# A change to a kernel

A Trainium2 kernel in raw Bass. Each change is traced through the code before it is run; then its result is given, and at the end why.

## The inputs

From the reference program:

~~~python
kernel_name = 'mk_gnn_resnorm_d4_gnn_r8_49c298'
~~~

The reference program's inputs, by name, type and shape:

~~~text
x: float32 [12500, 32]
src: int32 [412500]
dst: int32 [412500]
edge_attr_32: float32 [412500, 32]
edge_weight: float32 [412500]
L1_gnn_eps: float32 [5]
L1_gnn_W1: float32 [5, 32, 32]
L1_gnn_b1: float32 [5, 32]
L1_gnn_W2: float32 [5, 32, 32]
L1_gnn_b2: float32 [5, 32]
L2_gnn_weight: float32 [32, 32]
L3_gnn_w_src: float32 [32]
L3_gnn_w_tgt: float32 [32]
L3_gnn_gate_bias: float32 [1]
~~~

## The kernel

This version passes the check below. Parts that the changes do not touch are left out, as marked.

~~~python
from contextlib import ExitStack
import concourse.bass as bass
from concourse import mybir
F32 = mybir.dt.float32
BF16 = mybir.dt.bfloat16
I32 = mybir.dt.int32
ALU = mybir.AluOpType
ACT = mybir.ActivationFunctionType
X = mybir.AxisListType.X
P = 128
D = 32
G = 62
EC = P * G
HB = 98
NP = HB * P
BG = 14
BPC = HB // BG
ROWS = P * HB
REC = D + 1
WIN = 256
YA = D + 1
BANK = 512
EPS = 1e-5
TILE = 125
QUAD = 4
FILLS = 16
RUN = 8
class Chunk:
    def __init__(self, turn, slot):
        self.turn, self.slot = turn, slot
        self.number = 2 * turn + slot
class Block:
    def __init__(self, turn, place):
        self.turn, self.place = turn, place
        self.number = 14 * turn + place
        self.chunk = 2 * turn + place // BPC
        self.par = place // BPC
        self.b = place % BPC
        self.slot = place % 2
        self.h0 = BG * self.b
    def ahead(self, k):
        return Block(self.turn + (self.place + k) // 14, (self.place + k) % 14)
def build_program(nc, x, src, dst, edge_attr, edge_weight, eps, w1, b1, w2, b2, w_lin, w_src, w_tgt,
                  gate_bias, out):
    N = x.shape[0]
    E = src.shape[0]
    L = eps.shape[0]
    NCH = -(-E // EC)
    TURNS = NCH // 2
    BLOCKS = NCH * BPC
    FULL = (NCH - 1) * EC
    LAST_P = (E - FULL) // G
    LAST_G = (E - FULL) % G
    NT = NP + 2 * P
    QUADS = E // (QUAD * TILE)
    TILES = QUAD * QUADS
    REST = N - (P - 1) * HB
    assert NCH % 2 == 0 and x.shape[1] == D and 0 < REST <= HB
    assert 96 <= LAST_P < P - 1 and LAST_G > 0 and E % (QUAD * TILE) == 0
    slot_dram = [nc.dram_tensor(f"slot_table{c}", (ROWS + EC, REC), F32, kind="Internal").ap() for c in range(NCH)]
    row_dram = nc.dram_tensor("row_table", (NCH, 2, HB, P), BF16, kind="Internal").ap()
    w_dram = nc.dram_tensor("slot_weight", (NCH, P, HB), F32, kind="Internal").ap()
    x2p_dram = nc.dram_tensor("x2_parts", (NT, 3 * D), BF16, kind="Internal").ap()
    bp_dram = nc.dram_tensor("target_parts", (NT, 4), BF16, kind="Internal").ap()
    t_dram = nc.dram_tensor("node_table", (NT, D), F32, kind="Internal").ap()
    y_dram = nc.dram_tensor("gated_table", (NT, D + 2), F32, kind="Internal").ap()
    z_dram = nc.dram_tensor("sum_table", (NT, REC), F32, kind="Internal").ap()
    with ExitStack() as ctx:
        def sb(name, shape, dt=F32, scope=ctx):
            return scope.enter_context(nc.sbuf_tensor(name, shape, dt))
        def sem(name):
            return ctx.enter_context(nc.semaphore(name))
        banks = ctx.enter_context(nc.psum_tensor("banks", [P, 8, BANK], F32))
# ... lines 74 to 77 left out
        part_col = sb("part_col", [P, 3])
        iota_d = sb("iota_d", [P, WIN, 2], BF16)
        iota_r = sb("iota_r", [P, P, 2], BF16)
        zeros = sb("zeros", [P, BG * REC // 2])
        eps_col = sb("eps_col", [P, 1])
# ... lines 83 to 95 left out
        dl = sb("dl", [P, NCH, G], BF16, sort)
        iota_h = sb("iota_h", [P, HB, 2], BF16, sort)
        spread = sb("spread", [NCH, 1], F32, sort)
        below = sb("below", [P, P], BF16, sort)
        band = sb("band", [P, 2 * P], BF16, sort)
        earlier = sb("earlier", [P, G, P], BF16, sort)
# ... lines 102 to 123 left out
        before = sb("before", [P, 2, 31, HB, 2], BF16, sort)
# ... lines 125 to 132 left out
        hot_t = sb("hot_t", [P, 2, BG * P], BF16, mid)
        hot_d = sb("hot_d", [P, 2, BG // 2, WIN, 2], BF16, mid)
        msg = sb("msg", [P, 2, BG, 3 * D], BF16, mid)
        total = sb("total", [P, 2, BG, D], F32, mid)
# ... lines 137 to 146 left out
        hot_td = sb("hot_td", [P, 2, 2, BG * P], BF16, late)
        hot_d3 = sb("hot_d3", [P, 2, BG // 2, WIN, 2], BF16, late)
        hot_s = hot_d3[:, :, :, 0:P, :]
        total3 = sb("total3", [P, 2, BG, D], F32, late)
# ... lines 151 to 182 left out
        class GeneralRoom:
            def __init__(self, words):
                at = [0]
                def take(n, dt=F32):
                    at[0] += n
                    piece = words[0:TILE, at[0] - n:at[0]]
                    return piece if dt is F32 else piece.bitcast(dt)
                self.ends = take(2 * QUAD, I32).rearrange("p (a j) -> p a j", a=2)
                self.attr = take(QUAD * D).rearrange("p (j f) -> p j f", f=D)
                self.weight = take(QUAD)
                self.got, self.got2 = take(D + 2), take(D + 2)
                self.key, self.dump, self.count, self.logit, self.moved = (take(1), take(1), take(1), take(1),
                                                                           take(1))
                self.target = take(1, I32)
                self.wide, self.same, self.lower = take(TILE), take(TILE), take(TILE)
                self.msg, self.totals = take(REC), take(REC)
        gen = GeneralRoom(agg)
        room01 = NodeRoom(lo_bc, hot_d)
        room23 = NodeRoom(dl_bc, hot_d3)
        rooms = (room01, room01, room23, room23)
        grid = banks[:, :, :].rearrange("p c n -> p (c n)")[:, 0:HB * D].rearrange("p (b f) -> p b f", f=D)
        groups = [range(h, min(h + 4, HB)) for h in range(0, HB, 4)]
        made, numbered, edges_in, x_in, cleared = (sem("made"), sem("numbered"), sem("edges_in"),
                                                   sem("x_in"), sem("cleared"))
        lows_made, lows_turned, base_made, base_spread, digits_made = (
            sem("lows_made"), sem("lows_turned"), sem("base_made"), sem("base_spread"), sem("digits_made"))
        hot_h_made, grouped, group_copied, prefixed, prefix_copied = (
            sem("hot_h_made"), sem("grouped"), sem("group_copied"), sem("prefixed"), sem("prefix_copied"))
        ranked, moved_made, moved_done, lodl_made, rows_turned, rows_copied = (
            sem("ranked"), sem("moved_made"), sem("moved_done"), sem("lodl_made"), sem("rows_turned"),
            sem("rows_copied"))
        rows_out = [sem(f"rows_out{s}") for s in (0, 1)]
        recs_in = [sem(f"recs_in{s}") for s in (0, 1)]
        slots_zeroed = [sem(f"slots_zeroed{s}") for s in (0, 1)]
        scattered = [sem(f"scattered{s}") for s in (0, 1)]
        staged = sem("staged")
        worst_made, worst_summed, flagged = sem("worst_made"), sem("worst_summed"), sem("flagged")
        hot_t_made = [sem(f"hot_t_made{q}") for q in range(4)]
        hot_d_made = [sem(f"hot_d_made{q}") for q in range(4)]
        gathered = [sem(f"gathered{q}") for q in range(4)]
# ... lines 223 to 262 left out
        def wait_alone(eng, semaphore, value):
            eng.wait_ge(semaphore, value)
            eng.sem_inc(passed, 1)
        def chunks(eng, first=0):
            with eng.Fori(first, TURNS - 1) as i:
                for slot in (0, 1):
                    yield Chunk(i, slot), False
            for slot in (0, 1):
                yield Chunk(TURNS - 1, slot), slot == 1
        def sweep(eng):
            with eng.Fori(0, TURNS - 1) as i:
                for place in range(14):
                    yield Block(i, place), 14
            for place in range(14):
                yield Block(TURNS - 1, place), 13 - place
        def straight():
            for n in range(BLOCKS):
                yield Block(n // 14, n % 14), BLOCKS - 1 - n
        def window_base(eng, entry):
            reg = eng.alloc_register(nc.get_next_instruction_name() + "_base")
            eng.load([reg], windows[0:1, bass.ds(entry, 1)])
            return eng.snap(reg, donate=True, min_val=0, max_val=NP)
        def fast_or_general(eng, fast, general):
            eng.wait_ge(flagged, 1)
            irregular = eng.value_load(flag[0:1, 0:1], min_val=0, max_val=1)
            with eng.If(irregular < 1):
                fast()
            with eng.Else():
                general()
        def node_view(table, cols):
            return table[0:NP, cols].rearrange("(l h) f -> l h f", h=HB)
        row = lambda v: v.rearrange("(a n) -> a n", a=1)
        last_layer = L - 1
        general_tables = (x, t_dram[0:N, :], t_dram[0:N, :], y_dram[0:N, :])
        block = ctx.enter_context(nc.Block())
        @block.sync
        def _(sp):
# ... lines 300 to 311 left out
            def zero_slots(c):
                sp.dma_start(slot_dram[c.number][0:ROWS, :].rearrange(
                    "(p r) q -> p (r q)", p=P).rearrange("p (a w) -> p a w", a=BG),
                    zeros[:, :].unsqueeze(1).to_broadcast([P, BG, BG * REC // 2])
                ).then_inc(slots_zeroed[c.slot], 16)
            def load_recs(c):
                sp.dma_start(recs[:, c.slot, :, 0:D],
                             edge_attr[bass.ds(c.number * EC, EC), :].rearrange("(p g) f -> p g f", g=G)
                             ).then_inc(recs_in[c.slot], 16)
                sp.dma_start(w_now[:, c.slot, :],
                             edge_weight[bass.ds(c.number * EC, EC)].rearrange("(p g) -> p g", g=G)
                             ).then_inc(recs_in[c.slot], 16)
# ... lines 324 to 350 left out
            for number in range(2, NCH):
# ... lines 352 to 354 left out
                if number < NCH - 1:
                    load_recs(c)
                else:
                    load_last_recs(c)
            sp.wait_ge(nodes_zeroed, 32)
            def load_params(layer):
                room = rooms[layer]
                if layer == 1:
                    sp.wait_ge(params_cleared[1], 2)
                    for q in range(4):
# ... lines 365 to 367 left out
                        sp.dma_start(room.b1_col[d, :], b1[last_layer, :].rearrange("(n a) -> n a", a=1)
                                     ).then_inc(params_in[1], 16)
                    sp.dma_start(room.b2_all, b2[last_layer:last_layer + 1, :].to_broadcast([P, D])
                                 ).then_inc(params_in[1], 16)
                    sp.dma_start(room.scale, row(eps)[:, last_layer:last_layer + 1].to_broadcast([P, 1])
                                 ).then_inc(params_in[1], 16)
                if layer == 2:
                    sp.wait_ge(params_cleared[2], 1)
                    for q in range(4):
                        d = slice(q * D, (q + 1) * D)
                        sp.dma_start(room.wt[d, 0, d], w_lin).then_inc(params_in[2], 16)
                    sp.dma_start(room.vec_src, row(w_src).to_broadcast([P, D])).then_inc(params_in[2], 16)
                    sp.dma_start(room.vec_tgt, row(w_tgt).to_broadcast([P, D])).then_inc(params_in[2], 16)
                    sp.dma_start(room.bias, row(gate_bias).to_broadcast([P, 1])).then_inc(params_in[2], 16)
            def store_out():
                sp.wait_ge(ready[3], 1)
                sp.dma_start(out[0:(P - 1) * HB, :].rearrange("(l h) f -> l h f", h=HB), xs[0:P - 1, :, :]
                             ).then_inc(stored[3], 16)
                sp.dma_start(out[(P - 1) * HB:N, :].rearrange("(l h) f -> l h f", h=REST), xs[P - 1:P, 0:REST, :]
                             ).then_inc(stored[3], 16)
                sp.wait_ge(stored[3], 32)
            def load_dl(blk):
                sp.dma_start(dl_bc[:, blk.b, :],
                             row_dram[bass.ds(blk.chunk, 1), 1, blk.h0:blk.h0 + BG, :]
                             .rearrange("c h r -> c (h r)").to_broadcast([P, BG * P])
                             ).then_inc(dl_in[blk.b], 16)
            def load_lo3(blk):
                sp.dma_start(lo_bc3[:, blk.b, :],
                             row_dram[bass.ds(blk.chunk, 1), 0, blk.h0:blk.h0 + BG, :]
                             .rearrange("c h r -> c (h r)").to_broadcast([P, BG * P])
                             ).then_inc(lo_in[blk.b], 16)
            def load_chunk(q, chunk, par):
                base = window_base(sp, chunk + 1)
                if q == 0:
                    sp.dma_start(x_win[:, par, :, :], x2p_dram[bass.ds(base, WIN), :].rearrange(
                        "(a p) f -> p a f", p=P)).then_inc(chunk_in[0][par], 16)
                    sp.dma_start(w_chunk[:, par, :], w_dram[bass.ds(chunk, 1), :, :].rearrange(
                        "c p h -> (c p) h")).then_inc(chunk_in[0][par], 16)
                else:
                    with nc.allow_non_contiguous_dma(reason="rows of four"):
                        sp.dma_start(b_win[:, par, :, :], bp_dram[bass.ds(base, WIN), :].rearrange(
                            "(a p) f -> p a f", p=P)).then_inc(chunk_in[1][par], 16)
            def fast():
# ... lines 411 to 444 left out
            def load_tiles(layer):
                if layer == 0:
                    sp.sem_inc(quads_done, 1)
                with sp.Fori(0, QUADS) as t:
                    sp.wait_ge(quads_done, t + (QUADS * layer + 1))
                    edges = lambda v: v[bass.ds(t * (QUAD * TILE), QUAD * TILE)].rearrange("(p j) -> p j", j=QUAD)
                    sp.dma_start(gen.ends[:, 0, :], edges(src)).then_inc(ends_in[layer], 16)
                    sp.dma_start(gen.ends[:, 1, :], edges(dst)).then_inc(ends_in[layer], 16)
# ... lines 453 to 457 left out
            def general():
                for layer in range(4):
                    sp.dma_start(z_dram.rearrange("(p a) q -> p a q", p=P),
                                 zeros[:, 0:REC].unsqueeze(1).to_broadcast([P, NT // P, REC])).then_inc(z_zeroed, 16)
                    load_tiles(layer)
                    sp.wait_ge(tiles_done, layer + 1)
                    sp.dma_start(rooms[layer].hs, node_view(z_dram, slice(0, D))).then_inc(z_back, 16)
                    if layer == 2:
                        with nc.allow_non_contiguous_dma(reason="one word per node"):
                            sp.dma_start(deg[:, :].unsqueeze(2), node_view(z_dram, slice(D, D + 1))
                                         ).then_inc(z_back, 16)
                    load_params(layer)
# ... lines 470 to 474 left out
                    if layer == 2:
                        sp.dma_start(node_view(y_dram, slice(0, D)), room23.hs).then_inc(stored[2], 16)
                        with nc.allow_non_contiguous_dma(reason="one word per node"):
                            sp.dma_start(node_view(y_dram, slice(D, D + 1)), room23.a.unsqueeze(2)
                                         ).then_inc(stored[2], 16)
                            sp.dma_start(node_view(y_dram, slice(D + 1, D + 2)), room23.b.unsqueeze(2)
                                         ).then_inc(stored[2], 16)
                        sp.wait_ge(stored[2], 48)
# ... lines 483 to 485 left out
        def _(pool):
# ... lines 487 to 497 left out
            for tile, pattern, base, mult in (
                    (part_col[:, 0:1], [[0, 1]], 0, 1), (part_col[:, 1:2], [[0, 1]], 1, 1),
                    (part_col[:, 2:3], [[0, 1]], 1 + P, 1), (iota_h[:, :, :], [[1, HB], [0, 2]], 0, 0),
                    (iota_r[:, :, :], [[1, P], [0, 2]], 0, 0), (iota_d[:, :, :], [[1, WIN], [0, 2]], 1, 0), (edge_no[:, :], [[1, G]], 0, G)):
                pool.iota(tile, pattern=pattern, base=base, channel_multiplier=mult,
                          allow_small_or_imprecise_dtypes=True).then_inc(numbered, 1)
# ... lines 504 to 516 left out
            for number in range(NCH):
                scatter_chunk(Chunk(number // 2, number % 2), 4 if number == NCH - 1 else 2)
            for slot in (0, 1):
                pool.wait_ge(scattered[slot], 16 * G * TURNS)
            def fast():
                pool.wait_ge(flagged, 1)
            def general():
# ... lines 524 to 527 left out
                for layer in range(4):
                    table = general_tables[layer]
                    cols = table.shape[1]
                    half, past = layer // 2, 16 * QUADS * (layer % 2)
                    if layer:
                        pool.wait_ge(stored[layer - 1], 48 if layer == 3 else 16)
                    pool.wait_ge(z_zeroed, 16 * (layer + 1))
                    with pool.Fori(0, QUADS) as t:
                        wait_alone(pool, ends_in[layer], 32 * t + 32)
                        for j in range(QUAD):
                            near = 1 if layer == 2 else 0
                            pool.indirect_dma_start(
                                out=gen.got[:, 0:cols], out_offset=None, in_=table,
                                in_offset=bass.IndirectOffsetOnAxis(ap=gen.ends[:, near, j:j + 1], axis=0)
                            ).then_inc(rows_got[half][j], 16)
                            if layer == 3:
                                pool.indirect_dma_start(
# ... lines 545 to 548 left out
                            pool.indirect_dma_start(
                                out=z_dram, out_offset=bass.IndirectOffsetOnAxis(ap=gen.target, axis=0),
                                in_=gen.totals, in_offset=None, compute_op=ALU.add).then_inc(tile_out[half][j], 16)
                            wait_alone(pool, tile_out[half][j], 16 * t + (past + 16))
                        pool.sem_inc(quads_done, 1)
                    pool.sem_inc(tiles_done, 1)
            fast_or_general(pool, fast, general)
        across = lambda v: v.unsqueeze(2).to_broadcast([P, HB, D])
        along = lambda v: v.unsqueeze(1).to_broadcast([P, HB, D])
        @block.vector
        def _(dve):
            v = nc.vector
            v.memset(src_n[96:P, NCH - 1, :], 1 << 21)
            v.memset(zeros[:, :], 0.0)
            dve.drain().then_inc(cleared, 1)
            v.memset(xs[:, :, :], 0.0)
            v.memset(eps_col[:, :], EPS)
            v.memset(windows[:, :], NP)
            v.memset(most[:, :], 0.0)
            v.memset(band[:, :], 0.0)
            dve.drain().then_inc(cleared, 1)
            v.memset(band[:, P - 1:P], 1.0)
            dve.wait_ge(numbered, 10)
            v.tensor_copy(ident_bf[:, :], ident[:, :])
            v.tensor_tensor(stack[:, :], ident[:, 0:D], ident[:, D:2 * D], ALU.add)
            dve.drain()
            v.tensor_tensor(stack[:, :], stack[:, :], ident[:, 2 * D:3 * D], ALU.add)
            dve.wait_ge(edges_in, 16 * (7 + P - 1 - LAST_P))
            v.tensor_reduce(low[:, :], dst_n[:, :, :], X, ALU.min)
            v.tensor_reduce(high[:, :], dst_n[:, :, :], X, ALU.max)
            dve.drain().then_inc(lows_made, 1)
            v.tensor_scalar(digit[:, :, :], src_n[:, :, :], (1.0 + 2e-6) / HB, P - 0.7, ALU.mult, ALU.min)
            dve.drain()
            v.scalar_tensor_tensor(out=rest[:, :, :], in0=digit[:, :, :], scalar=-float(HB), in1=src_n[:, :, :],
                                   op0=ALU.mult, op1=ALU.add)
            dve.drain()
            v.tensor_scalar(under[:, :, :], rest[:, :, :], 0.0, None, ALU.is_lt)
            dve.drain()
            v.tensor_tensor(lo[:, :, :], digit[:, :, :], under[:, :, :], ALU.subtract)
            v.scalar_tensor_tensor(out=hi[:, :, :], in0=under[:, :, :], scalar=float(HB), in1=rest[:, :, :],
                                   op0=ALU.mult, op1=ALU.add)
            dve.wait_ge(lows_turned, 1)
            v.tensor_reduce(base_col[:, 0:1], banks[0:NCH, 1, 0:P], X, ALU.min)
            v.tensor_reduce(base_col[:, 1:2], banks[0:NCH, 2, 0:P], X, ALU.max)
            dve.drain()
            v.tensor_scalar(base_wide[:, :], ones[0:NCH, :], base_col[:, 0:1], None, ALU.mult)
            v.tensor_tensor(spread[:, :], base_col[:, 1:2], base_col[:, 0:1], ALU.subtract)
            dve.drain().then_inc(base_made, 1)
            v.tensor_scalar(spread[:, :], spread[:, :], WIN - 0.5, None, ALU.is_ge)
            dve.wait_ge(base_spread, 1)
            v.tensor_copy(base_all[:, :], banks[:, 3, 0:NCH])
            v.tensor_copy(windows[:, 1:1 + NCH], banks[0:1, 3, 0:NCH])
            dve.drain()
            v.scalar_tensor_tensor(out=dl[:, :, :], in0=dst_n[:, :, :], scalar=1.0,
                                   in1=base_all[:, :].unsqueeze(2).to_broadcast([P, NCH, G]),
                                   op0=ALU.add, op1=ALU.subtract)
            dve.drain()
            dve.sem_inc(before_used, 2)
            pairs = lambda tile, c: tile[:, bass.ds(c.number, 1), :].rearrange("p c (a t) -> p (c a) t", t=2)
            by_h = lambda t: t.unsqueeze(2).to_broadcast([P, 31, HB, 2])
            def make_hot_h(c):
                v.tensor_tensor(hot_h[:, c.slot], by_h(pairs(hi, c)),
                                iota_h[:, :, :].unsqueeze(1).to_broadcast([P, 31, HB, 2]), ALU.is_equal
                                ).then_inc(hot_h_made, 1)
            def rank_chunk(c):
                dve.wait_ge(prefix_copied, FILLS * c.number + FILLS + 4)
                mine = before[:, c.slot]
                v.tensor_tensor(mine, mine, hot_h[:, c.slot], ALU.mult)
                dve.wait_ge(moved_done, c.number + 1)
                v.tensor_tensor(moved[:, 0], hot_h[:, c.slot], by_h(pairs(lo, c)), ALU.mult)
                dve.drain()
                v.tensor_tensor(mine[:, :, 0:49, :], mine[:, :, 0:49, :], mine[:, :, 49:98, :], ALU.add)
                dve.drain()
                v.tensor_tensor(mine[:, :, 0:24, :], mine[:, :, 0:24, :], mine[:, :, 25:49, :], ALU.add)
                dve.drain()
                v.tensor_reduce(rank[:, :, :], mine[:, :, 0:25, :].rearrange("p a h t -> p a t h"), X, ALU.add)
                dve.drain().then_inc(before_used, 1)
                flat = rank[:, :, :].rearrange("p a t -> p (a t)")
                v.tensor_copy(rank_bf[:, :, :], rank[:, :, :])
                v.tensor_tensor(most[:, :], most[:, :], flat, ALU.max)
                v.scalar_tensor_tensor(out=spot[:, :], in0=flat, scalar=float(HB),
                                       in1=hi[:, bass.ds(c.number, 1), :].rearrange("p c g -> p (c g)"),
                                       op0=ALU.mult, op1=ALU.add)
                dve.drain()
                v.scalar_tensor_tensor(out=spill[:, :], in0=spot[:, :], scalar=float(ROWS), in1=edge_no[:, :],
                                       op0=ALU.is_ge, op1=ALU.mult)
                dve.drain()
                v.scalar_tensor_tensor(out=idx[:, bass.ds(c.number, 1), :].rearrange("p c g -> p (c g)"),
                                       in0=spot[:, :], scalar=float(ROWS), in1=spill[:, :], op0=ALU.min, op1=ALU.add
                                       ).then_inc(ranked, 1)
                v.tensor_tensor(hot_r[:, :, :, :], rank_bf[:, :, :].unsqueeze(2).to_broadcast([P, 31, P, 2]),
                                iota_r[:, :, :].unsqueeze(1).to_broadcast([P, 31, P, 2]), ALU.is_equal)
                v.tensor_tensor(moved[:, 1], hot_h[:, c.slot], by_h(pairs(dl, c)), ALU.mult)
                dve.drain().then_inc(moved_made, 1)
            make_hot_h(Chunk(0, 0))
            for c, last in chunks(dve):
                if not last:
                    make_hot_h(Chunk(c.turn + c.slot, 1 - c.slot))
                rank_chunk(c)
            v.tensor_reduce(worst[:, 0:1], most[:, :], X, ALU.max)
            dve.drain()
            v.tensor_scalar(worst[:, 0:1], worst[:, 0:1], P - 0.5, None, ALU.is_ge)
            dve.drain().then_inc(worst_made, 1)
            dve.wait_ge(worst_summed, 1)
            v.tensor_scalar(flag[:, 0:1], banks[0:1, 7, 0:1], 1.0, None, ALU.min)
            dve.drain().then_inc(flagged, 1)
            def split(parts_of, rest):
                for q in range(3):
                    v.tensor_copy(parts_of(q), rest)
                    dve.drain()
                    if q < 2:
                        v.tensor_tensor(rest, rest, parts_of(q), ALU.subtract)
                        dve.drain()
            def nodes(layer, sums, fast):
                room = rooms[layer]
                if layer == 1:
# ... lines 665 to 675 left out
                    for g, blocks in enumerate(groups):
                        dve.wait_ge(projected[1], g + 1)
                        n = len(blocks)
                        v.tensor_tensor(room.hs[:, blocks[0]:blocks[0] + n, :],
                                        room.b2_all.unsqueeze(1).to_broadcast([P, n, D]),
                                        banks[:, 4 + g % 4, 0:n * D].rearrange("p (b f) -> p b f", f=D), ALU.add
                                        ).then_inc(evacuated[1], 1)
# ... lines 683 to 725 left out
                if layer < 2 and fast:
# ... lines 727 to 729 left out
                    dve.drain()
                    split(lambda q: parts[:, :, q, :], room.hs)
                if layer == 2:
                    dve.wait_ge(params_in[2], 16 * 7)
# ... lines 734 to 742 left out
                    v.tensor_scalar(room.b, room.b, room.bias, None, ALU.add)
                    dve.drain()
                    if fast:
                        v.tensor_copy(room.b_left, room.b)
                        v.memset(room.b_parts, 0.0)
                        v.memset(agg3[:, :], 0.0)
                        dve.drain()
                        split(lambda q: parts3[:, :, q, 0:D], room.hs)
                        split(lambda q: parts3[:, :, q, D], room.a)
                        split(lambda q: room.b_parts[:, :, q], room.b_left)
                dve.drain().then_inc(ready[layer], 1)
            def make_hot_d(q, blk, hot):
                if q < 2:
                    dve.drain()
                dve.wait_ge(summed[q], blk.number + 1)
                half = BG // 2
                ids = lodl[:, bass.ds(blk.chunk, 1), HB + blk.h0:HB + blk.h0 + BG].rearrange(
                    "p c (a t) -> p (c a) t", t=2)
                v.tensor_tensor(hot[:, blk.slot], ids.unsqueeze(2).to_broadcast([P, half, WIN, 2]),
                                iota_d[:, :, :].unsqueeze(1).to_broadcast([P, half, WIN, 2]), ALU.is_equal
                                ).then_inc(hot_d_made[q], 1)
            def make_hot_t(q, blk):
                dve.drain()
                dve.wait_ge(lo_in[blk.b], 16 * blk.chunk + (16 + 16 * NCH * q))
                dve.wait_ge(gathered[q], blk.number + 1)
                v.tensor_scalar(hot_t[:, blk.slot, :], lo_bc[:, blk.b, :], part_col[:, 0:1], None, ALU.is_equal
                                ).then_inc(hot_t_made[q], 1)
            def make_hot_td(q, blk):
                dve.wait_ge(dl_in[blk.b], 16 * blk.chunk + (16 + 16 * NCH * (q - 2)))
                dve.wait_ge(gathered[q], blk.number + 1)
                for k in (0, 1):
                    v.tensor_scalar(hot_td[:, blk.slot, k, :], dl_bc[:, blk.b, :], part_col[:, 1 + k:2 + k], None,
                                    ALU.is_equal).then_inc(hot_t_made[q], 1)
            def add_sums(q, table, before_chunk, par, seen):
                dve.wait_ge(summed[q], seen)
                base = window_base(dve, before_chunk)
                dve.drain()
                nodes_of = table[0:3 * D, bass.ds(base, WIN)]
                v.tensor_tensor(nodes_of, nodes_of, banks[0:3 * D, 6 + par, 0:WIN], ALU.add).then_inc(added[q], 1)
            def start_sweep(q):
                if q != 2:
                    dve.sem_inc(added[q], 1)
            def sum_sources():
                start_sweep(0)
                first = Block(0, 0)
                make_hot_t(0, first)
                make_hot_t(0, first.ahead(1))
                for blk, more in sweep(dve):
                    if more >= 2:
                        make_hot_t(0, blk.ahead(2))
                    make_hot_d(0, blk, hot_d)
                    if blk.b == 1:
                        add_sums(0, agg, blk.chunk, 1 - blk.par, blk.number + 1)
                add_sums(0, agg, NCH, 1, BLOCKS + 2)
                dve.drain().then_inc(added[0], 1)
            def sum_edges():
                start_sweep(1)
                def take(blk):
                    dve.wait_ge(gathered[1], blk.number + 3)
                    dve.wait_ge(rec_back[blk.b], 16 * blk.chunk + 16)
                    v.tensor_tensor(total[:, blk.slot], banks[:, blk.slot, 0:BG * D].rearrange(
                        "p (g f) -> p g f", f=D), rec_in[:, blk.b, :, 0:D], ALU.add).then_inc(taken[1], 1)
                first = Block(0, 0)
                make_hot_t(1, first)
                make_hot_t(1, first.ahead(1))
                take(first)
                for blk, more in sweep(dve):
                    if more >= 1:
                        take(blk.ahead(1))
                    dve.wait_ge(first_made[1], blk.number + 1)
                    part = lambda q: msg[:, blk.slot, :, q * D:(q + 1) * D]
                    v.scalar_tensor_tensor(out=left[:, blk.slot], in0=total[:, blk.slot], scalar=0.0, in1=part(0),
                                           op0=ALU.max, op1=ALU.subtract).then_inc(rest_made[1], 1)
                    if more >= 2:
                        make_hot_t(1, blk.ahead(2))
                    make_hot_d(1, blk, hot_d)
                    if blk.b == 1:
                        add_sums(1, agg, blk.chunk, 1 - blk.par, blk.number + 1)
                    dve.wait_ge(second_made[1], blk.number + 1)
                    v.tensor_tensor(part(2), left[:, blk.slot], part(1), ALU.subtract).then_inc(msg_made[1], 1)
                add_sums(1, agg, NCH, 1, BLOCKS + 2)
                dve.drain().then_inc(added[1], 1)
            def sum_targets():
                def take(blk):
                    dve.wait_ge(gathered[2], blk.number + 3)
                    dve.wait_ge(chunk_in[0][blk.par], 32 * blk.turn + 32)
                    v.tensor_tensor(total3[:, blk.slot], banks[:, 7, 0:BG * D].rearrange("p (g f) -> p g f", f=D),
                                    w_chunk[:, blk.par, blk.h0:blk.h0 + BG].unsqueeze(2).to_broadcast([P, BG, D]),
                                    ALU.mult).then_inc(taken[2], 1)
                first = Block(0, 0)
# ... lines 833 to 853 left out
            def make_hot_s(blk):
                dve.wait_ge(summed[2], blk.number + 1)
                ids = lodl[:, bass.ds(blk.chunk, 1), blk.h0:blk.h0 + BG].rearrange("p c (a t) -> p (c a) t", t=2)
                v.tensor_tensor(hot_s[:, blk.slot], ids.unsqueeze(2).to_broadcast([P, BG // 2, P, 2]),
                                iota_r[:, :, :].unsqueeze(1).to_broadcast([P, BG // 2, P, 2]), ALU.is_equal
                                ).then_inc(hot_d_made[2], 1)
                v.tensor_scalar(msg_z[:, blk.slot, :, D],
                                lodl[:, bass.ds(blk.chunk, 1), HB + blk.h0:HB + blk.h0 + BG].rearrange(
                                    "p c g -> p (c g)"), 0.5, None, ALU.is_ge).then_inc(hot_d_made[2], 1)
            def sum_gated():
                start_sweep(3)
                def make_hots(blk):
                    dve.wait_ge(lo_in[blk.b], 16 * blk.chunk + (16 + 32 * NCH))
                    dve.wait_ge(gathered[3], blk.number + 1)
                    v.tensor_scalar(hot_t3[:, blk.slot, :], lo_bc3[:, blk.b, :], part_col[:, 0:1], None, ALU.is_equal
                                    ).then_inc(hot_t_made[3], 1)
                    make_hot_td(3, blk)
                def found(blk):
                    return banks[:, blk.slot, 0:BG * 36].rearrange("p (g f) -> p g f", f=36)
                def make_logits(blk):
                    dve.wait_ge(gathered[3], blk.number + 3)
                    v.tensor_reduce(logit[:, blk.slot, :], found(blk)[:, :, D:36], X, ALU.add
                                    ).then_inc(logits_made, 1)
                def take(blk):
                    dve.wait_ge(gated, blk.number + 1)
                    v.tensor_tensor(total3[:, blk.slot], found(blk)[:, :, 0:D],
                                    gate[:, blk.slot, :].unsqueeze(2).to_broadcast([P, BG, D]), ALU.mult
                                    ).then_inc(taken[3], 1)
                first = Block(0, 0)
# ... lines 883 to 889 left out
                for blk, more in sweep(dve):
                    if more >= 1:
                        take(blk.ahead(1))
                    dve.wait_ge(first_made[3], blk.number + 1)
                    part = lambda q: msg3[:, blk.slot, :, q * D:(q + 1) * D]
                    v.tensor_tensor(left3[:, blk.slot], total3[:, blk.slot], part(0), ALU.subtract
                                    ).then_inc(rest_made[3], 1)
# ... lines 897 to 907 left out
            def fast():
# ... lines 909 to 914 left out
                dve.drain()
                split(lambda q: parts[:, :, q, :], room01.hs)
                dve.drain().then_inc(parts_made, 1)
                sum_sources()
# ... lines 919 to 925 left out
            def general():
# ... lines 927 to 933 left out
                for layer in range(4):
                    half, past = layer // 2, 16 * QUADS * (layer % 2)
                    key = 0 if layer == 2 else 1
                    with dve.Fori(0, QUADS) as t:
                        for j in range(QUAD):
# ... lines 939 to 947 left out
                            dve.wait_ge(keys_turned, number + 1)
                            v.tensor_scalar(gen.same, banks[0:TILE, 0, 0:TILE], gen.key, None, ALU.is_equal)
                            dve.drain()
                            v.tensor_tensor(gen.wide, gen.same, gen.lower, ALU.mult)
# ... lines 952 to 956 left out
                            dve.drain()
                            dve.wait_ge(rows_got[half][j], 16 * t + (past + 16))
                            v.tensor_tensor(gen.target, gen.moved, gen.key, ALU.add)
                            if layer == 0:
# ... lines 961 to 990 left out
            def copy_prefixes(c):
                act.wait_ge(grouped, c.number + 1)
                s.copy(in_group[:, :], banks[:, 0, 0:HB]).then_inc(group_copied, 1)
                act.wait_ge(before_used, c.number + 1)
                for k in range(FILLS):
                    n = 2 if k < FILLS - 1 else 1
                    act.wait_ge(prefixed, FILLS * c.number + k + 1)
                    s.copy(before[:, c.slot, 2 * k:2 * k + n, :, :].rearrange("p a h t -> p a t h"),
                           banks[:, 1 + k % 4, 0:2 * n * HB].rearrange("p (a t h) -> p a t h", t=2, h=HB)
                           ).then_inc(prefix_copied, 1)
            def copy_moved(c):
                act.wait_ge(moved_done, c.number + 2)
                s.copy(lodl[:, bass.ds(c.number, 1), :].rearrange("p c h -> p (c h)"), banks[:, 5, 0:2 * HB]
                       ).then_inc(lodl_made, 1)
                act.wait_ge(rows_turned, c.number + 1)
                act.wait_ge(rows_out[c.slot], 16 * c.turn + 16)
                s.copy(rows_now[:, c.slot, :], banks[0:HB, 6, 0:2 * P]).then_inc(rows_copied, 1)
                act.wait_ge(rows_copied, c.number + 2)
                act.dma_start(row_dram[bass.ds(c.number, 1), :, :, :].rearrange("c q h r -> h (c q) r"),
                              rows_now[:, c.slot, :].rearrange("h (q r) -> h q r", q=2)
                              ).then_inc(rows_out[c.slot], 16)
# ... lines 1012 to 1018 left out
            def root(layer):
                act.wait_ge(centred[layer], 1)
                s.activation(stat[:, :], stat[:, :], ACT.Sqrt, bias=eps_col[:, :], scale=1.0 / D
                             ).then_inc(rooted[layer], 1)
            def nodes(layer):
                room = rooms[layer]
                def copy_rows(g):
                    act.wait_ge(inner_turned[layer], g + 1)
                    if layer == 2 and g >= 2:
                        act.wait_ge(projected[2], g - 1)
                    m = len(groups[g]) * D
                    s.copy(room.inner[0:m, g % 2, :], banks[0:m, g % 2, 0:P]).then_inc(inner_copied[layer], 1)
# ... lines 1031 to 1047 left out
            def load_lo(blk):
                act.dma_start(lo_bc[:, blk.b, :],
                              row_dram[bass.ds(blk.chunk, 1), 0, blk.h0:blk.h0 + BG, :]
                              .rearrange("c h r -> c (h r)").to_broadcast([P, BG * P])
                              ).then_inc(lo_in[blk.b], 16)
            def load_rec(blk):
                act.dma_start(rec_in[:, blk.b, :, :].rearrange("p g q -> p (g q)"),
                              slot_dram[blk.chunk][0:ROWS, :]
                              .rearrange("(p h) q -> p h q", h=HB)[:, blk.h0:blk.h0 + BG, :]
                              .rearrange("p g q -> p (g q)")).then_inc(rec_back[blk.b], 16)
            def sum_sources():
                first = Block(0, 0)
                for k in range(BPC):
                    load_lo(first.ahead(k))
                for blk, more in sweep(act):
                    act.wait_ge(gathered[0], blk.number + 3)
                    act.wait_ge(summed[0], blk.number + 1)
                    for j, n in ((0, 5), (1, 5), (2, 4)):
                        s.copy(msg[:, blk.slot, 5 * j:5 * j + n, :].rearrange("p g f -> p (g f)"),
                               banks[:, 3 * blk.slot + j, 0:3 * D * n]).then_inc(taken[0], 1)
                    if more >= BPC:
                        load_lo(blk.ahead(BPC))
            def sum_edges():
                def make_first(blk):
                    act.wait_ge(taken[1], blk.number + 1)
                    act.wait_ge(summed[1], blk.number + 1)
                    s.activation(msg[:, blk.slot, :, 0:D], total[:, blk.slot], ACT.Relu).then_inc(first_made[1], 1)
                def keep_weight(blk):
                    if blk.b == 0:
                        act.wait_ge(w_out[blk.par], 16 * blk.turn + 16)
                    s.copy(w_col[:, blk.par, blk.h0:blk.h0 + BG], rec_in[:, blk.b, :, D]).then_inc(w_copied, 1)
                    act.wait_ge(w_copied, blk.number + 1)
                    if blk.b == BPC - 1:
                        act.dma_start(w_dram[bass.ds(blk.chunk, 1), :, :].rearrange("c p h -> (c p) h"),
                                      w_col[:, blk.par, :]).then_inc(w_out[blk.par], 16)
                def load(blk):
                    if blk.b == 0:
                        act.wait_ge(scattered[blk.par], 16 * G * blk.turn + 16 * G)
                    load_rec(blk)
                    load_lo(blk)
                first = Block(0, 0)
                for k in range(BPC):
                    load(first.ahead(k))
                make_first(first)
                for blk, more in straight():
                    if more >= 1:
                        make_first(blk.ahead(1))
                    keep_weight(blk)
                    if more >= BPC:
                        load(blk.ahead(BPC))
                    act.wait_ge(rest_made[1], blk.number + 1)
                    s.copy(msg[:, blk.slot, :, D:2 * D], left[:, blk.slot]).then_inc(second_made[1], 1)
                for slot in (0, 1):
                    act.wait_ge(w_out[slot], 16 * (TURNS + 1))
            def sum_targets():
                def make_first(blk):
                    act.wait_ge(taken[2], blk.number + 1)
                    act.wait_ge(summed[2], blk.number + 1)
                    s.copy(msg_z[:, blk.slot, :, 0:D], total3[:, blk.slot]).then_inc(first_made[2], 1)
                make_first(Block(0, 0))
                for blk, more in sweep(act):
                    if more >= 1:
                        make_first(blk.ahead(1))
                    act.wait_ge(rest_made[2], blk.number + 1)
                    s.copy(msg_z[:, blk.slot, :, D + 1:2 * D + 1], left3[:, blk.slot]).then_inc(second_made[2], 1)
            def sum_gated():
                def make_gate(blk):
                    act.wait_ge(logits_made, blk.number + 1)
                    s.activation(gate[:, blk.slot, :], logit[:, blk.slot, :], ACT.Sigmoid).then_inc(gated, 1)
                def make_first(blk):
                    act.wait_ge(taken[3], blk.number + 1)
                    act.wait_ge(summed[3], blk.number + 1)
                    s.copy(msg3[:, blk.slot, :, 0:D], total3[:, blk.slot]).then_inc(first_made[3], 1)
# ... lines 1121 to 1144 left out
            def general():
                for layer in range(4):
                    if layer == 3:
                        with act.Fori(0, TILES) as t:
                            act.wait_ge(gate_in, t + 1)
                            s.activation(gen.logit, gen.logit, ACT.Sigmoid).then_inc(gate_out, 1)
                    nodes(layer)
# ... lines 1152 to 1165 left out
            def group_of(tile, g):
                return tile[:, g // 2, :, g % 2]
# ... lines 1168 to 1205 left out
            def turn_sums(q, table):
                pe.wait_ge(added[q], NCH + 3)
                by_block = table[:, 0:NP].rearrange("k (l h) -> k h l", h=HB)
                for h in range(HB):
                    mm = t.matmul(grid[:, h, :], by_block[:, h, :], stack[:, :], start=True, stop=True)
                mm.then_inc(turned[q], 1)
# ... lines 1212 to 1221 left out
                def turn(g):
                    blocks = groups[g]
                    t.transpose(banks[0:len(blocks) * D, g % 2, 0:P],
                                room.hs[:, blocks[0]:blocks[-1] + 1, :].rearrange("p b f -> p (b f)"),
                                ident[:, :]).then_inc(inner_turned[layer], 1)
                def project(g):
                    if layer == 1:
                        pe.wait_ge(rectified, g + 1)
                    if g >= 4:
                        pe.wait_ge(evacuated[layer], g - 3)
                    rows = room.inner2 if layer == 1 else room.inner
                    m = len(groups[g]) * D
                    t.matmul(banks[:, 4 + g % 4, 0:m], rows[0:m, g % 2, :],
                             room.wt[0:m, 1 if layer == 1 else 0, 0:m], start=True, stop=True
                             ).then_inc(projected[layer], 1)
# ... lines 1237 to 1252 left out
            def start_sums(q):
                t.matmul(banks[0:3 * D, 7, 0:WIN], null[0:1, 0:3 * D], null[0:1, 0:WIN], start=True, stop=True
                         ).then_inc(summed[q], 2)
            def slots_of(blk, g):
                return slice(g * P, (g + 1) * P)
            def sum_block(q, blk, rows, hot):
                pe.wait_ge(hot_d_made[q], blk.number + 1)
                if blk.b == 0:
                    pe.wait_ge(added[q], blk.chunk + 1)
                for g in range(BG):
                    mm = t.matmul(banks[0:3 * D, 6 + blk.par, 0:WIN], rows[:, blk.slot, g, :],
                                  hot[:, blk.slot, g // 2, :, g % 2],
                                  start=(blk.b == 0 and g == 0), stop=(blk.b == BPC - 1 and g == BG - 1))
                mm.then_inc(summed[q], 1)
            def sum_sources():
                def gather(blk):
                    pe.wait_ge(hot_t_made[0], blk.number + 1)
                    for g in range(BG):
                        mm = t.matmul(banks[:, 3 * blk.slot + g // 5, 3 * D * (g % 5):3 * D * (g % 5 + 1)],
                                      hot_t[:, blk.slot, slots_of(blk, g)],
                                      parts[:, blk.h0 + g, :, :].rearrange("p q f -> p (q f)"), start=True, stop=True)
                    mm.then_inc(gathered[0], 1)
# ... lines 1275 to 1282 left out
            def sum_edges():
                def gather(blk):
                    pe.wait_ge(hot_t_made[1], blk.number + 1)
                    for g in range(BG):
                        for q in range(3):
                            mm = t.matmul(banks[:, blk.slot, D * g:D * g + D], hot_t[:, blk.slot, slots_of(blk, g)],
                                          parts[:, blk.h0 + g, q, :], start=(q == 0), stop=(q == 2))
                    mm.then_inc(gathered[1], 1)
                first = Block(0, 0)
                gather(first)
                gather(first.ahead(1))
                for blk, more in sweep(pe):
                    if more >= 2:
                        pe.wait_ge(taken[1], blk.number + 1)
                        gather(blk.ahead(2))
                    pe.wait_ge(msg_made[1], blk.number + 1)
                    sum_block(1, blk, msg, hot_d)
# ... lines 1300 to 1304 left out
                def gather(blk):
                    pe.wait_ge(hot_t_made[2], 2 * blk.number + 2)
                    pe.wait_ge(chunk_in[0][blk.par], 32 * blk.turn + 32)
                    for g in range(BG):
                        for k in (0, 1):
                            for q in range(3):
                                mm = t.matmul(banks[:, 7, D * g:D * g + D], hot_td[:, blk.slot, k, slots_of(blk, g)],
                                              x_win[:, blk.par, k, q * D:(q + 1) * D], start=(k == 0 and q == 0),
                                              stop=(k == 1 and q == 2))
                    mm.then_inc(gathered[2], 1)
                def scatter(blk):
                    pe.wait_ge(hot_d_made[2], 2 * blk.number + 2)
                    pe.wait_ge(msg_made[2], blk.number + 1)
                    for g in range(BG):
                        at = REC * g
                        for first, end, cols in ((0, D + 1, D + 1), (D + 1, 2 * D + 1, D), (2 * D + 1, 3 * D + 1, D)):
                            mm = t.matmul(banks[:, blk.b, at:at + cols], hot_s[:, blk.slot, g // 2, :, g % 2],
                                          msg_z[:, blk.slot, g, first:end], start=False, stop=False,
                                          skip_group_check=True)
                    mm.then_inc(summed[2], 1)
# ... lines 1325 to 1334 left out
                def gather(blk):
                    pe.wait_ge(hot_t_made[3], 3 * blk.number + 3)
                    pe.wait_ge(chunk_in[1][blk.par], 16 * blk.turn + 16)
                    for g in range(BG):
                        at = 36 * g
                        for q in range(3):
                            t.matmul(banks[:, blk.slot, at:at + YA], hot_t3[:, blk.slot, slots_of(blk, g)],
                                     parts3[:, blk.h0 + g, q, :], start=(q == 0), stop=(q == 2))
                        for k in (0, 1):
                            mm = t.matmul(banks[:, blk.slot, at + YA:at + 36], hot_td[:, blk.slot, k, slots_of(blk, g)],
                                          b_win[:, blk.par, k, 0:3], start=(k == 0), stop=(k == 1))
                    mm.then_inc(gathered[3], 1)
# ... lines 1347 to 1374 left out
            def general():
                for layer in range(4):
                    with pe.Fori(0, TILES) as i:
                        number = i + TILES * layer
                        pe.wait_ge(keys_made, number + 1)
                        t.matmul(banks[0:TILE, 0, 0:TILE], gen.wide, ident[0:TILE, 0:TILE], start=True, stop=True
                                 ).then_inc(keys_turned, 1)
                        pe.wait_ge(same_made, number + 1)
                        t.matmul(banks[0:TILE, 1, 0:REC], gen.same, gen.msg, start=True, stop=True
                                 ).then_inc(tile_sum, 1)
                    if layer in (1, 2):
                        nodes(layer)
            fast_or_general(pe, fast, general)
_INS = ["x", "src", "dst", "edge_attr_32", "edge_weight", "L1_gnn_eps", "L1_gnn_W1", "L1_gnn_b1",
        "L1_gnn_W2", "L1_gnn_b2", "L2_gnn_weight", "L3_gnn_w_src", "L3_gnn_w_tgt", "L3_gnn_gate_bias"]
def kernel(**inputs):
# ... lines 1391 to 1395 left out
    for name in _INS:
        a = np.ascontiguousarray(inputs[name])
        arrays[name] = a
        args.append(nc.dram_tensor(name, a.shape, mybir.dt.from_np(a.dtype), kind="ExternalInput").ap())
    n, d = inputs["x"].shape
    args.append(nc.dram_tensor("out", (n, d), F32, kind="ExternalOutput").ap())
# ... lines 1402 to 1405 left out
~~~

## The check

Each version is built for the chip and then run in the instruction-level simulator with its race detector on. The run must end, and the outputs must be finite and agree with the reference within bounds. A version can fail by a data race, a semaphore race, a deadlock, NaN or inf, wrong values, a read of memory that it has not written, or a refusal by the build. The simulator fills memory that was never written with NaN and refuses most reads of bytes that still belong to an earlier tile.

## Change 1, to the kernel above

~~~diff
--- before.py
+++ after.py
@@ -201,6 +201,9 @@
         room23 = NodeRoom(dl_bc, hot_d3)
         rooms = (room01, room01, room23, room23)
         grid = banks[:, :, :].rearrange("p c n -> p (c n)")[:, 0:HB * D].rearrange("p (b f) -> p b f", f=D)
+        far = lambda bank, first, n: banks[:, bank, first:first + n].bitcast(BF16).rearrange(
+            "p (h t) -> p h t", t=2)
+        far_h, far_r, far_d = far(7, P, HB), far(7, 2 * P, P), far(5, 0, WIN)
         groups = [range(h, min(h + 4, HB)) for h in range(0, HB, 4)]
         made, numbered, edges_in, x_in, cleared = (sem("made"), sem("numbered"), sem("edges_in"),
                                                    sem("x_in"), sem("cleared"))
@@ -569,6 +572,8 @@
             dve.drain().then_inc(cleared, 1)
             v.memset(band[:, P - 1:P], 1.0)
             dve.wait_ge(numbered, 10)
+            v.tensor_copy(banks[:, 7, P:P + HB], iota_h[:, :, :].rearrange("p h t -> p (h t)").bitcast(F32))
+            v.tensor_copy(banks[:, 7, 2 * P:3 * P], iota_r[:, :, :].rearrange("p h t -> p (h t)").bitcast(F32))
             v.tensor_copy(ident_bf[:, :], ident[:, :])
             v.tensor_tensor(stack[:, :], ident[:, 0:D], ident[:, D:2 * D], ALU.add)
             dve.drain()
@@ -608,7 +613,7 @@
             by_h = lambda t: t.unsqueeze(2).to_broadcast([P, 31, HB, 2])
             def make_hot_h(c):
                 v.tensor_tensor(hot_h[:, c.slot], by_h(pairs(hi, c)),
-                                iota_h[:, :, :].unsqueeze(1).to_broadcast([P, 31, HB, 2]), ALU.is_equal
+                                far_h.unsqueeze(1).to_broadcast([P, 31, HB, 2]), ALU.is_equal
                                 ).then_inc(hot_h_made, 1)
             def rank_chunk(c):
                 dve.wait_ge(prefix_copied, FILLS * c.number + FILLS + 4)
@@ -637,7 +642,7 @@
                                        in0=spot[:, :], scalar=float(ROWS), in1=spill[:, :], op0=ALU.min, op1=ALU.add
                                        ).then_inc(ranked, 1)
                 v.tensor_tensor(hot_r[:, :, :, :], rank_bf[:, :, :].unsqueeze(2).to_broadcast([P, 31, P, 2]),
-                                iota_r[:, :, :].unsqueeze(1).to_broadcast([P, 31, P, 2]), ALU.is_equal)
+                                far_r.unsqueeze(1).to_broadcast([P, 31, P, 2]), ALU.is_equal)
                 v.tensor_tensor(moved[:, 1], hot_h[:, c.slot], by_h(pairs(dl, c)), ALU.mult)
                 dve.drain().then_inc(moved_made, 1)
             make_hot_h(Chunk(0, 0))
@@ -758,8 +763,9 @@
                 half = BG // 2
                 ids = lodl[:, bass.ds(blk.chunk, 1), HB + blk.h0:HB + blk.h0 + BG].rearrange(
                     "p c (a t) -> p (c a) t", t=2)
+                steps = far_d if q == 1 else iota_d[:, :, :]
                 v.tensor_tensor(hot[:, blk.slot], ids.unsqueeze(2).to_broadcast([P, half, WIN, 2]),
-                                iota_d[:, :, :].unsqueeze(1).to_broadcast([P, half, WIN, 2]), ALU.is_equal
+                                steps.unsqueeze(1).to_broadcast([P, half, WIN, 2]), ALU.is_equal
                                 ).then_inc(hot_d_made[q], 1)
             def make_hot_t(q, blk):
                 dve.drain()
@@ -797,6 +803,7 @@
                 dve.drain().then_inc(added[0], 1)
             def sum_edges():
                 start_sweep(1)
+                v.tensor_copy(banks[:, 5, 0:WIN], iota_d[:, :, :].rearrange("p h t -> p (h t)").bitcast(F32))
                 def take(blk):
                     dve.wait_ge(gathered[1], blk.number + 3)
                     dve.wait_ge(rec_back[blk.b], 16 * blk.chunk + 16)
~~~

### Trace

1. The diff, hunk by hunk.
 - Hunk 1: `far` builds bf16 views of PSUM. `far_h` is bank 7, words 128..225. `far_r` is bank 7, words 256..383. `far_d` is bank 5, words 0..255.
 - Hunk 2: after `dve.wait_ge(numbered, 10)`, two fp32 copies fill `far_h` from `iota_h` and `far_r` from `iota_r`.
 - Hunk 3: `make_hot_h` reads `far_h` as in1.
 - Hunk 4: the `hot_r` compare in `rank_chunk` reads `far_r` as in1.
 - Hunk 5: `make_hot_d` reads `far_d` for q == 1, else `iota_d`.
 - Hunk 6: `sum_edges` on the vector engine copies `iota_d` into bank 5 after `start_sweep(1)`.
 No semaphore, increment or wait is changed.

2. Shapes and bytes. `iota_h` is [P, 98, 2] bf16, so flattened and cast to F32 it is [P, 98], and the destination `P:P + HB` is 98 words. `iota_r` gives 128 words into 256..383. `iota_d` gives 256 words into 0..255. Each range ends before word 512, so each stays inside one bank. Going back, `far` turns n words into 2n bf16 and regroups them as [P, n, 2], which gives [P,98,2], [P,128,2] and [P,256,2]. With `unsqueeze(1)` these broadcast to [P,31,98,2], [P,31,128,2] and [P,7,256,2], the same shapes as before.

3. Does an fp32 copy keep two packed bf16 values? Both halves hold the same integer (`[0, 2]` in the pattern). A pair of 1.0 is 0x3F803F80, an ordinary normal fp32; a pair of 0 is 0x00000000. The largest values are 97, 127 and 256, all exact in bf16 and all normal fp32 words. No pair forms a NaN or a subnormal, so fp32 to fp32 returns the same bits.

4. Operand legality. The Trainium skill's PSUM page lets VectorE write 4-byte dtypes and read any dtype at an element-aligned address, and allows at most one PSUM tensor input. The writes are fp32. The compares read bf16 from PSUM as in1, while in0 is `hi`, `rank_bf` or `lodl`. `rank_bf` and `lodl` are written by `v.tensor_copy` and `s.copy`, and `hi` is written by the vector engine with the same view used before. The declarations of those three are left out, but each is indexed as a stand-alone named tensor, whereas PSUM is one tensor `banks` that fills all eight banks. So there is one PSUM input per instruction.

5. Are the sources written at the first read? The printed iota loop gives seven increments of `numbered`, `iota_h`, `iota_r` and `iota_d` among them. The wait is for 10, so three further ones sit in the omitted gpsimd lines. If the total is 10, the wait covers every iota. The same wait already guarded the old readers of `iota_h` and `part_col`, and no later `numbered` wait appears in the printed vector code. The new copies stand after it, so they read no earlier than that guard allows.

6. Read after write for `far_h` and `far_r`. Neighbours: the copies are followed by the `ident_bf` copy and the `stack` add, then `dve.drain()`, then many more drains before `make_hot_h(Chunk(0, 0))`. `far_r` is first read later still, in `rank_chunk`. That closes both.

7. Who else touches bank 7 during sorting? Printed uses: `lows_turned` results in banks 1 and 2, `base_spread` in 3, group counts in 0, prefixes in `1 + k % 4` (k = 0 → 1, k = 3 → 4, k = 15 → 4), moved in 5, rows in 6. Bank 7 appears only in `flag`, read as `banks[0:1, 7, 0:1]`. The tensor-engine bodies `count_before` and `move` are omitted, but every printed consumer of their results names banks 0 to 6. Could the worst-sum matmul collide with a `far_r` read in bank 7? It depends on `worst_made`, incremented by a drain after the last `rank_chunk`, hence after its last compare. The flag read then follows `worst_summed`. Word 0 is outside both far ranges as well.

8. Can bank 7 be overwritten before the last `far_h` read? `start_sums(0)` writes words 0..255 of bank 7, over `far_h`. It belongs to the fast body, entered after `wait_ge(flagged, 1)`, and `flagged` comes after all ranking. Later writers there (`sum_block`, `project`, the q = 2 gather) start with `start=True`, so remains of `far_h` do not add in.

9. Bank 5 at the new copy. Earlier users: source gathers with slot 1, j = 2 use bank 3*1+2 = 5 and the scalar engine copies it out; then `turn_sums(0)` writes `grid`, words 0..3135, covering banks 0..5 and part of 6. `turn_sums(0)` waits `added[0] >= NCH + 3`: 1 from the sweep start, NCH from trips with b == 1, one from the last `add_sums`, one from the drain, exactly NCH + 3. The last `add_sums` needs `summed[0] >= BLOCKS + 2`, which is all blocks summed, each of which needs its scalar copies. Their wait in the tensor engine is in omitted lines, yet `msg` feeds those sums. Vector `nodes(0)` reads the grid before `sum_edges`; its wait on `turned[0]` is in omitted lines, and reading the sums requires it. The copy follows in vector program order, after the drain that increments `ready[0]`.

10. Does anything write or read bank 5 while `sum_edges` runs? Gather(1) uses bank `blk.slot`, 0 or 1, up to word 447. Block sums use `6 + par`. `start_sums(1)` uses 7. The vector `take` reads 0 or 1. The scalar `sum_edges` touches SBUF only. A middle trip, block 20 (turn 1, place 6, slot 0, par 0), uses banks 0 and 6. Bank 5 is left to the vector engine alone, so no bank conflict arises.

11. Read after write for `far_d`. After the copy, `make_hot_t(1, first)` begins with `dve.drain()`, and `make_hot_d` with q == 1 drains again. The first compare sees settled words.

12. End of `far_d`. `turn_sums(1)` overwrites bank 5. It waits for NCH + 3 on `added[1]`, whose last unit comes from `dve.drain().then_inc(added[1], 1)` after the last compare. That closes the write after read.

13. Could `far_d` leak into the q = 2 scatter, which uses `start=False` on banks 0..6? Grid blocks 80..95 cover bank 5 words 0..511 on all partitions with `start=True`, so the old words are gone, and vector writes do not alter written-bits. The state entering layer 2 is unchanged.

14. Other branches. q == 0 and q == 3 still read `iota_d`. The general path never calls `make_hot_d`, and its banks 0 and 1 and node banks are written with their own starts. `make_hot_h` and `hot_r` run before the branch, with the filled bank 7.

15. Weighing: no fault was found. The riskiest access is the bank 5 fill and its reads beside the tensor engine; it is bounded before by `nodes(0)` reading the grid and after by the drain on `added[1]`. The remaining doubt lies in the omitted tensor-engine lines for bank 7 during sorting. The forecast is a pass.

Verdict before the run: it passes the check (chance of passing: 87 in 100).

### Result

The version passed the check. It also gave the right result on a Trainium2 chip.

## Why change 1 passed

A near version failed with a data race:

~~~text
PsumBankConflict: PSUM bank conflict (core 0): PE WRITE(banks) and the earlier DVE READ(banks) both use PSUM bank 6, partitions 0-31, and nothing orders them: the earlier instruction is DVE instruction #44 and engine PE is only synchronized with DVE instructions through #43.
Prior Instruction I-11822 : DVE TensorTensor out=[dt.bfloat16@hot_h_set:[[12152, 128], [1, 6076]]] in=[dt.bfloat16@hi_set:R[DVE_tmp_11831][[3224, 128], [2, 31], [0, 98], [1, 2]], dt.bfloat16@banks_set+6656:[[8192, 128], [0, 31], [1, 196]]] op=AluOpType.is_equal  update:S[hot_h_made]++1
[cut]
~~~

From that version to this one:

~~~diff
--- before.py
+++ after.py
@@ -204,5 +204,5 @@
         far = lambda bank, first, n: banks[:, bank, first:first + n].bitcast(BF16).rearrange(
             "p (h t) -> p h t", t=2)
-        far_h, far_r, far_d = far(6, 256, HB), far(6, 256 + HB, P), far(7, 256, WIN)
+        far_h, far_r, far_d = far(7, P, HB), far(7, 2 * P, P), far(5, 0, WIN)
         groups = [range(h, min(h + 4, HB)) for h in range(0, HB, 4)]
         made, numbered, edges_in, x_in, cleared = (sem("made"), sem("numbered"), sem("edges_in"),
@@ -573,8 +573,6 @@
             v.memset(band[:, P - 1:P], 1.0)
             dve.wait_ge(numbered, 10)
-            v.tensor_copy(banks[:, 6, 256:256 + HB], iota_h[:, :, :].rearrange("p h t -> p (h t)").bitcast(F32))
-            v.tensor_copy(banks[:, 6, 256 + HB:256 + HB + P],
-                          iota_r[:, :, :].rearrange("p h t -> p (h t)").bitcast(F32))
-            v.tensor_copy(banks[:, 7, 256:256 + WIN], iota_d[:, :, :].rearrange("p h t -> p (h t)").bitcast(F32))
+            v.tensor_copy(banks[:, 7, P:P + HB], iota_h[:, :, :].rearrange("p h t -> p (h t)").bitcast(F32))
+            v.tensor_copy(banks[:, 7, 2 * P:3 * P], iota_r[:, :, :].rearrange("p h t -> p (h t)").bitcast(F32))
             v.tensor_copy(ident_bf[:, :], ident[:, :])
             v.tensor_tensor(stack[:, :], ident[:, 0:D], ident[:, D:2 * D], ALU.add)
@@ -766,5 +764,5 @@
                 ids = lodl[:, bass.ds(blk.chunk, 1), HB + blk.h0:HB + blk.h0 + BG].rearrange(
                     "p c (a t) -> p (c a) t", t=2)
-                steps = far_d if q < 2 else iota_d[:, :, :]
+                steps = far_d if q == 1 else iota_d[:, :, :]
                 v.tensor_tensor(hot[:, blk.slot], ids.unsqueeze(2).to_broadcast([P, half, WIN, 2]),
                                 steps.unsqueeze(1).to_broadcast([P, half, WIN, 2]), ALU.is_equal
@@ -806,4 +804,5 @@
             def sum_edges():
                 start_sweep(1)
+                v.tensor_copy(banks[:, 5, 0:WIN], iota_d[:, :, :].rearrange("p h t -> p (h t)").bitcast(F32))
                 def take(blk):
                     dve.wait_ge(gathered[1], blk.number + 3)
~~~

The easiest break was a bank shared with TensorE. Two engines must not touch one PSUM bank and quadrant unordered, even at disjoint words. The rule is in the message ("both use PSUM bank 6, partitions 0-31") and in the Trainium skill's PSUM page.

The near version kept `far_h` at `far(6, 256, HB)`. The message's offset 6656 is 6*1024 + 512 bf16 elements, word 256 of bank 6. The DVE read is the `is_equal` of `make_hot_h`. The PE write is not named; likely it is the row turn behind `rows_turned`, whose result is read at `banks[0:HB, 6, 0:2 * P]`. In the vector stream `make_hot_h` for chunk c + 1 comes after the `moved_made` drain of chunk c - 1. A row turn of chunk c - 1 that waits only for that drain is therefore not ordered against the compare, which fits the message's "only synchronized with DVE instructions through #43".

Now `far(7, P, HB)` and `far(7, 2 * P, P)` use bank 7, whose only printed user in the sort is `flag`, after `worst_summed`. `start_sums(0)` writes there only past `flagged`.

The near version's `far_d` in bank 7 would have met the odd-chunk sums at `6 + blk.par`, since `make_hot_d` for one block waits only for the sums two blocks back; that fault was not run. Bank 5 avoids it in `sum_edges`, where gathers use banks 0 and 1 and sums 6 and 7. Source gathers reach bank 5 (3 + 2), hence `q == 1` only. The later `turn_sums(1)` waits for `NCH + 3`, whose last unit follows the final drain.

The trace in hindsight. The forecast was right. Steps 7 and 10 decided it by listing each bank's users; steps 8, 9 and 12 bound the reads in time, and the recounted `NCH + 3`, words 0..3135 and blocks 80..95 hold.

Step 10 is false in "The scalar `sum_edges` touches SBUF only": its DMAs also read `row_dram` and the slot tables and write `w_dram`. It touches no PSUM, so the finding stands.

Steps 5, 7, 9, 13 and 14 rested partly on left-out lines, and they are not the only ones; among those lines are three `numbered` increments, `count_before` and `move`, the waits on `taken[0]` and `turned[0]` and the call order, the start of the layer 2 sums, and part of `general`. The pass supports the first two for the simulated run, since the sort runs before the branch. The other items lie in one branch or the other, and no output says which branch ran.

To carry over. When a constant moves into spare PSUM words, list every engine's use of that whole bank and quadrant over the constant's lifetime, since disjoint words do not separate two engines. Check each phase apart: bank 5 is in use by the source gathers and free in `sum_edges`.
